# A change to a kernel

A Trainium2 kernel in raw Bass. Each change is traced through the code before it is run; then its result is given, and at the end why.

## The inputs

From the reference program:

~~~python
kernel_name = 'mk_macaron_d2_jaxref_r8_421d48'
~~~

The reference program's inputs, by name, type and shape:

~~~text
L0_attn_hidden_states: float32 [4, 512, 256]
L0_attn_q_w: float32 [256, 256]
L0_attn_q_b: float32 [256]
L0_attn_k_w: float32 [256, 256]
L0_attn_k_b: float32 [256]
L0_attn_v_w: float32 [256, 256]
L0_attn_v_b: float32 [256]
L0_attn_o_w: float32 [256, 256]
L0_attn_o_b: float32 [256]
L0_ffn_router_w: float32 [32, 256]
L0_ffn_gate_w: float32 [32, 96, 256]
L0_ffn_up_w: float32 [32, 96, 256]
L0_ffn_down_w: float32 [32, 256, 96]
L1_attn_D_param: float32 [256]
L1_attn_log_dt: float32 [256]
L1_attn_A_real_log: float32 [256, 8]
L1_attn_A_imag: float32 [256, 8]
L1_attn_C_re: float32 [256, 8]
L1_attn_C_im: float32 [256, 8]
L1_ffn_gate_w: float32 [8, 256]
L1_ffn_shared_wg: float32 [352, 256]
L1_ffn_shared_wu: float32 [352, 256]
L1_ffn_shared_wd: float32 [256, 352]
L1_ffn_exp_wg: float32 [8, 176, 256]
L1_ffn_exp_wu: float32 [8, 176, 256]
L1_ffn_exp_wd: float32 [8, 256, 176]
~~~

## The kernel

This version passes the check below. Parts that the changes do not touch are left out, as marked.

~~~python
from contextlib import ExitStack, nullcontext
from collections import namedtuple
import numpy as np
import concourse.bass as bass
from concourse import mybir
F32 = mybir.dt.float32
F16 = mybir.dt.float16
ALU = mybir.AluOpType
ACT = mybir.ActivationFunctionType
AXX = mybir.AxisListType.X
P = 128
HID = 256
HC = HID // P
NBLK = 4
BLK = 512
TPB = BLK // P
E0, I0, TOP0 = 32, 96, 4
E1, I1, TOP1, SHARED1 = 8, 176, 2, 352
C0 = E0 * I0 // P
C1 = -(-(E1 * I1 + SHARED1) // P)
R1 = E1 + SHARED1 // I1
WCOLS = HC * P + HC * P + HID
QCHUNKS = 2
LATE = C1 + QCHUNKS
UNIT = 1024
UNITS = LATE * WCOLS // UNIT
HEADS, HD = 16, 16
NS4 = 8
EPS = 1e-5
ATT_EPS = 1e-6
XS = 16.0
WS = 64.0
HS = 4.0
XW = 1.0 / (XS * WS)
P_SCALE = HS / (XS * WS)
HALF = 0.5
ROUTE1_SCALE = 2.5
NEVER = -1e30
TAKEN = -3e38
SENT0, SENT1 = 8 - TOP0, 8 - TOP1
LO_ROW = 32
PQB, PDT, PD = 0, 2, 4
PAR, PAI, PCR, PCI = 6, 22, 38, 54
PR0 = 70
PR1 = PR0 + HC * E0
PCOLS = PR1 + HC * E1
Ffn = namedtuple("Ffn", "phase chunks k0 r0 kind late")
def build(nc, x_in, w0_in, late_in, small_in, bias_in, ow_in, pick_in, ident_in, mask_in, routes, out):
    ctx = ExitStack()
    with ctx:
        def sb(name, shape, dt):
            return ctx.enter_context(nc.sbuf_tensor(name, shape, dt))
        def pb(name, shape, dt):
            return ctx.enter_context(nc.psum_tensor(name, shape, dt))
        def sem(name):
            return ctx.enter_context(nc.semaphore(name))
# ... lines 57 to 73 left out
        GH = P // HD
# ... lines 75 to 94 left out
        WORK = 5896
# ... lines 96 to 100 left out
        NSTAGE = 2
        STAGE = 3584
# ... lines 103 to 105 left out
        VW = 2 * (P + 1)
# ... lines 107 to 109 left out
        KR = 2048 + TPB * VW
        k_relu = work[:, KR:KR + 512].rearrange("p (s n) -> p s n", s=2)
        QP = KR + 512
# ... lines 113 to 115 left out
        bias_raw = work[0:64, S4_AT:S4_AT + 3 * HID]
        assert S4_AT + 3 * HID <= WORK and STAGE + UNIT <= S4_AT
        gate_ps = [pb("gate_ps0", [P, 512], F32), pb("gate_ps1", [P, 512], F32)]
        up_ps = [pb("up_ps0", [P, 512], F32), pb("up_ps1", [P, 512], F32)]
# ... lines 120 to 122 left out
        def y_tile(t):
            return y_ps[t // 2][:, (t % 2) * HID:(t % 2 + 1) * HID]
        ld_const = sem("ld_const")
        ld_x0 = sem("ld_x0")
        ld_x1 = sem("ld_x1")
        ld_x23 = sem("ld_x23")
        ld_late = sem("ld_late")
# ... lines 130 to 155 left out
        p_done = sem("p_done")
# ... lines 157 to 159 left out
        down_done = sem("down_done")
        x_done = sem("x_done")
        bias_hi = sem("bias_hi")
        bias_ready = sem("bias_ready")
# ... lines 164 to 177 left out
        s4_ps_done = sem("s4_ps_done")
# ... lines 179 to 183 left out
        FFNS = [Ffn(0, C0, 0, 0, 0, True), Ffn(2, C0, 4 * C0, 4, 0, False),
                Ffn(3, C1, 8 * C0, 8, 1, False), Ffn(5, C1, 8 * C0 + 4 * C1, 12, 1, False)]
        ATT_PHASE, S4_PHASE = 1, 4
        SHAPE = {0: (4, 1, 5), 1: (2, 2, 3)}
        TCH = 4
        for kind, chunks in ((0, C0), (1, C1)):
            ti, tp, ri = SHAPE[kind]
            assert ti * tp == TPB and 1 + ti * TCH + ri + 2 == chunks
        W_HI, W_LO = (w0_hi, w1_hi), (w0_lo, w1_lo)
        late_hi = w1_hi[:, :, :].rearrange("p c n -> p (c n)")
        late_lo = w1_lo[:, :, :].rearrange("p c n -> p (c n)")
        NEXP, NTOP = (E0, E1), (TOP0, TOP1)
        ROWS = (E0, R1)
        RT0 = (0, HC * E0)
        def nxt(b):
            return (b + 1) % NBLK if isinstance(b, int) else (b + 1) & (NBLK - 1)
        def odd(b):
            return b % 2 if isinstance(b, int) else b & 1
        def at(b):
            return b if isinstance(b, int) or b.max_val < NBLK else b & (NBLK - 1)
        def one(ap_index):
            return bass.ds(ap_index, 1)
        def unless_last(eng, b):
            return nullcontext() if isinstance(b, int) else eng.If(b < NBLK - 1)
        def each_block(eng, f, do):
            if f.late:
                do(0, True)
            with eng.Fori(1 if f.late else 0, NBLK) as b:
                do(b, False)
        def route_ahead(eng, f, b, do):
            with unless_last(eng, b):
                do(eng, f, b + 1)
            if f.phase == 2:
                with eng.If(b > NBLK - 2):
                    do(eng, FFNS[2], 0)
        TURN = 2
        ROUTES_AT_START = (0, 5)
        LEAD = 2
        S = {}
        s_at = [0]
        def s4_array(name, n=16):
            S[name] = work[:, S4_AT + s_at[0]:S4_AT + s_at[0] + n]
            s_at[0] += n
# ... lines 227 to 235 left out
        PREP_BANKS = (misc, aux_ps)
        TILE_BANKS = (misc, aux_ps, gate_ps[0], gate_ps[1])
        PAR_A, PAR_T = 2, 10
        def pe_split3(pe, outs, lhs_hi, lhs_lo, rhs_hi, rhs_lo, start, stop, group=True):
            steps = ((lhs_hi, rhs_hi), (lhs_hi, rhs_lo), (lhs_lo, rhs_hi))
            for n, (a, c) in enumerate(steps):
                last = pe.matmul(outs, a, c, start=start and n == 0, stop=stop and n == 2,
                                 skip_group_check=not group)
            return last
        def pe_inner(pe, outs, f, b, c, col):
            hi, lo = W_HI[f.kind], W_LO[f.kind]
            for hc in range(HC):
                a = col + hc * P
                last = pe_split3(pe, outs, hi[:, one(c), a:a + P], lo[:, one(c), a:a + P],
                                 xT_hi[:, hc, one(at(b)), :], xT_lo[:, hc, one(at(b)), :],
                                 hc == 0, hc == HC - 1)
            return last
        def pe_gate_up(pe, f, b, c, par):
            k = f.k0 + b * f.chunks + c
            pe.wait_ge(silu_done, k + 1)
            pe_inner(pe, gate_ps[par][:, :], f, b, c, 0).then_inc(gate_done, 1)
            pe.wait_ge(p_done, k + 1)
            pe_inner(pe, up_ps[par][:, :], f, b, c, HC * P).then_inc(up_done, 1)
        def pe_down(pe, f, b, c, par, first=False, final=False):
            k = f.k0 + b * f.chunks + c
            hi, lo = W_HI[f.kind], W_LO[f.kind]
            w = 2 * HC * P
            if first:
                pe.wait_ge(x_done, 4 * f.phase + b + 4)
            pe.wait_ge(h_lo_done, k + 3)
            for t in range(TPB):
                last = pe_split3(pe, y_tile(t), h_hi[:, par, t * P:(t + 1) * P],
                                 h_lo[:, par, t * P:(t + 1) * P],
                                 hi[:, one(c), w:w + HID], lo[:, one(c), w:w + HID],
                                 first and t % 2 == 0, final, group=False)
            last.then_inc(down_done, 1)
        def pe_transposes(pe, blk, t, slot, routes, bank=misc, banks=1):
            n = TPB * blk + t
            pe.wait_ge(xn_done, n + 1)
            if not (isinstance(n, int) and n < banks):
                pe.wait_ge(xT_lo_done, n + (1 - banks))
            if not (isinstance(routes, int) and routes == 0):
                pe.wait_ge(wT_done, routes)
            for hc in range(HC):
                last = pe.transpose(bank[:, hc * P:(hc + 1) * P], xn[:, slot, hc * P:(hc + 1) * P],
                                    ident[:, :])
            last.then_inc(xT_ps, 1)
        def pe_logits(pe, f, b):
            r, e, o = f.r0 + b, NEXP[f.kind], RT0[f.kind]
            pe.wait_ge(xT_lo_done, TPB * (4 * f.phase + b + 1))
            if not (isinstance(r, int) and r == 0):
                pe.wait_ge(wT_done, r)
            for t in range(TPB):
                for hc in range(HC):
                    last = pe_split3(pe, misc[:, t * e:(t + 1) * e],
                                     xT_hi[:, hc, one(at(b)), t * P:(t + 1) * P],
                                     xT_lo[:, hc, one(at(b)), t * P:(t + 1) * P],
                                     rt_hi[:, o + hc * e:o + (hc + 1) * e],
                                     rt_lo[:, o + hc * e:o + (hc + 1) * e], hc == 0, hc == HC - 1)
            last.then_inc(logits_ps, 1)
        def pe_turn_weights(pe, f, b):
            pe.wait_ge(wf_done, f.r0 + b + 1)
            for t in range(TPB):
                last = pe.transpose(misc[0:ROWS[f.kind], t * P:(t + 1) * P], wf[f.kind][:, t, :], ident[:, :])
            last.then_inc(wT_ps, 1)
        def pe_ffn(pe, f):
            ti, tp, ri = SHAPE[f.kind]
            last_c = f.chunks - 1
            def slot(b, c, par, splitting, turn=False):
                if splitting:
                    pe.wait_ge(w_lo_done, c + 2)
                pe_gate_up(pe, f, b, c + 1, par)
                if turn:
                    route_ahead(pe, f, b, pe_turn_weights)
                pe_down(pe, f, b, c - 1, par, first=isinstance(c, int) and c == 1)
            def do(b, splitting):
                nb = 4 * f.phase + b + 1
                slot(b, 1, 0, splitting)
                with pe.Fori(0, ti) as i:
                    for j in range(TCH):
                        if j == 1:
                            for n in range(tp):
                                pe_transposes(pe, nb, i * tp + n, n, f.r0 + b + 1, PREP_BANKS[n], tp)
                        slot(b, i * TCH + (2 + j), (1 + j) % 2, splitting)
                route_ahead(pe, f, b, pe_logits)
                slot(b, 2 + ti * TCH, 1, splitting)
                for c in range(3 + ti * TCH, last_c):
                    slot(b, c, (c + 1) % 2, splitting, turn=c == last_c - TURN)
                with unless_last(pe, b):
                    pe_gate_up(pe, f, b + 1, 0, 0)
                pe_down(pe, f, b, last_c - 1, 0)
                with unless_last(pe, b):
                    pe_gate_up(pe, f, b + 1, 1, 1)
                pe_down(pe, f, b, last_c, 1, final=True)
            at_start = f.phase in ROUTES_AT_START
            if at_start:
                pe_logits(pe, f, 0)
            if f.late:
                pe.wait_ge(w_lo_done, 1)
            pe_gate_up(pe, f, 0, 0, 0)
            if at_start:
                pe_turn_weights(pe, f, 0)
            if f.late:
                pe.wait_ge(w_lo_done, 2)
            pe_gate_up(pe, f, 0, 1, 1)
            each_block(pe, f, do)
        ATT = 4 * ATT_PHASE
        def pe_project_kv(pe, b, tiles):
# ... lines 344 to 346 left out
            for t in tiles:
                n = TPB * b + t
                if not (isinstance(n, int) and n < 2):
                    pe.wait_ge(k_exp, n - 1)
                pe.matmul(bank[t % 2][:, :], pick[:, 0:P], bias16[:, 0:2 * HID],
# ... lines 352 to 359 left out
        def pe_project_q(pe, b):
            for m in range(HC):
                if m == 1 and not isinstance(b, int):
                    pe.wait_ge(attn_done, TPB * b)
                for hc in range(HC):
                    last = pe_split3(pe, Q_BANKS[m][:, :], w1_hi[:, C1 + hc, m * P:(m + 1) * P],
                                     w1_lo[:, C1 + hc, m * P:(m + 1) * P],
                                     xT_hi[:, hc, one(at(b)), :], xT_lo[:, hc, one(at(b)), :],
                                     hc == 0, hc == HC - 1)
                last.then_inc(q_ps_done, 1)
        Q_BANKS = (up_ps[1], up_ps[0])
        RATIO_BANKS = (up_ps[0], up_ps[1], y_ps[0], y_ps[1])
        TURN_BANKS = (aux_ps, up_ps[0])
        def pe_sums(pe, b):
            pe.wait_ge(k_done, TPB * b + TPB)
            for t in range(TPB):
                for g in range(2):
                    last = pe.matmul(aux_ps[:, g * (P + 1):(g + 1) * (P + 1)],
                                     k_pos[:, t, g * P:(g + 1) * P], v_sb[:, t, g * P:g * P + P + 1],
                                     start=t == 0 and g == 0, stop=t == TPB - 1, skip_group_check=True)
            last.then_inc(sums_ps, 1)
        def pe_ratios(pe, b):
            pe.wait_ge(q_pos_done, 2 * b + 2)
            pe.wait_ge(sums_done, b + 1)
            pe.wait_ge(x_done, b + ATT + 4)
            for t in range(TPB):
                for g in range(2):
                    o = g * (P + GH)
                    last = pe.matmul(RATIO_BANKS[t][:, o:o + P + GH], q_pos[:, g, t * P:(t + 1) * P],
                                     kvz[:, g, :], start=True, stop=True)
                last.then_inc(ratio_ps, 1)
        def pe_turn_ratios(pe, b, t):
            n = TPB * b + t
            pe.wait_ge(ratio_done, n + 1)
            if t >= 2:
                pe.wait_ge(attn_done, n - 1)
            for g in range(2):
                last = pe.transpose(TURN_BANKS[t % 2][:, g * P:(g + 1) * P],
                                    ratio[:, t % 2, g * P:(g + 1) * P], ident[:, :])
            last.then_inc(attn_ps, 1)
        def pe_output(pe, b):
            pe.wait_ge(attn_done, TPB * b + TPB)
            for t in range(TPB):
                pe.matmul(y_tile(t), pick[:, P:2 * P], bias16[:, 2 * HID:3 * HID],
                          start=True, stop=False)
                for g in range(2):
                    last = pe.matmul(y_tile(t), attn[:, g, t * P:(t + 1) * P], o_w[:, g, :],
                                     start=False, stop=g == 1)
            last.then_inc(o_ps_done, 1)
# ... lines 409 to 424 left out
            last = NBLK - 1
            pe_sums(pe, last)
            pe_logits(pe, f_next, 0)
            pe_ratios(pe, last)
            for t in range(TPB):
                pe_turn_ratios(pe, last, t)
            pe_turn_weights(pe, f_next, 0)
            pe_output(pe, last)
        def pe_s4(pe):
            base = 4 * S4_PHASE
            pe.wait_ge(taps_done, 1)
            for b in range(NBLK):
                if b < NBLK - 1:
                    for t in range(TPB):
                        pe_transposes(pe, base + b + 1, t, t % 2, 12, TILE_BANKS[t], TPB)
                pe.wait_ge(xT_lo_done, TPB * (b + base + 1))
                pe.wait_ge(x_done, b + base + (3 if b else 4))
                for t in range(TPB):
                    for hc in range(HC):
                        o = (t % 2) * HID + hc * P
                        for lag in range(b + 1):
                            last = pe_split3(pe, S4_Y[b % 2][t // 2][:, o:o + P],
                                             xT_hi[:, hc, b - lag, t * P:(t + 1) * P],
                                             xT_lo[:, hc, b - lag, t * P:(t + 1) * P],
                                             diag_hi[:, lag, hc, :], diag_lo[:, lag, hc, :],
                                             lag == 0, lag == b)
                last.then_inc(s4_ps_done, 1)
            for t in range(TPB):
                pe_transposes(pe, base + NBLK, t, t % 2, 12, TILE_BANKS[t], TPB)
        @block.tensor
        def _(pe):
            pe.wait_ge(ld_const, CONSTS)
            pe.wait_ge(ready, 1)
            for t in range(TPB):
                pe_transposes(pe, 0, t, t % 2, 0, TILE_BANKS[t], TPB)
            pe_ffn(pe, FFNS[0])
            pe.wait_ge(w_lo_done, C0 + UNITS)
            pe_attention(pe, FFNS[1])
            pe_ffn(pe, FFNS[1])
            pe_ffn(pe, FFNS[2])
            pe_s4(pe)
            pe_ffn(pe, FFNS[3])
        def act_silu(a, f, b, c, par):
            k = f.k0 + b * f.chunks + c
            a.wait_ge(gate_done, k + 1)
            a.wait_ge(q_done, k + 1)
            a.activation(silu[:, par, :], gate_ps[par][:, :], ACT.Silu, scale=XW).then_inc(silu_done, 1)
        def act_h_hi(a, f, b, c, par):
            k = f.k0 + b * f.chunks + c
            a.wait_ge(q_done, k + 3)
            a.wait_ge(down_done, k + 1)
            a.activation(h_hi[:, par, :], qbuf[:, par, :], ACT.Copy).then_inc(h_hi_done, 1)
        def act_chunk(a, f, b, c, par):
            act_silu(a, f, b, c, par)
            act_h_hi(a, f, b, c, par)
        def act_xT_hi(a, blk, dst, t, bank=misc):
            n = TPB * blk + t
            a.wait_ge(xT_ps, n + 1)
            a.activation(xT_hi[:, :, one(dst), bass.ds(t * P, P)].rearrange("p h o n -> p h (o n)"),
                         bank[:, 0:HID].rearrange("p (h n) -> p h n", h=HC), ACT.Copy).then_inc(xT_hi_done, 1)
        def act_route_exp(a, f, b):
            a.wait_ge(shifted, f.r0 + b + 1)
            if f.kind == 0:
                a.activation(ex[:, :, :], wf[0][:, :, :], ACT.Exp).then_inc(expd, 1)
            else:
                a.activation(ex[:, :, 0:E1], lb[1][:, :, 0:E1], ACT.Exp, scale=-1.0).then_inc(expd, 1)
        def act_weights_T(a, f, b):
            r, rows = f.r0 + b, ROWS[f.kind]
            a.wait_ge(wT_ps, r + 1)
            if not (isinstance(r, int) and r == 0):
                a.wait_ge(wT_out, 16 * r)
            a.activation(wT[0:rows, :], misc[0:rows, 0:BLK], ACT.Copy).then_inc(wT_done, 1)
        def act_weights_hi(a, n, s):
            a.wait_ge(ld_w[s], (n - s) * (16 // NSTAGE) + 16)
            a.activation(w0_hi[:, one(n), :], stage[:, s, :], ACT.Copy, scale=WS).then_inc(w_hi_done, 1)
        def act_load_weights(a, n, s):
            a.wait_ge(w_lo_done, n - 1)
            a.dma_start(stage[:, s, :], w0_in[one(n)].rearrange("o p n -> (o p) n")).then_inc(ld_w[s], 16)
        def act_load_late(a, n):
            a.wait_ge(w_lo_done, n + C0)
            a.dma_start(stage_late, late_in[one(n)].rearrange("o p n -> (o p) n")).then_inc(ld_late, 16)
        def act_late(a, n):
            a.wait_ge(ld_late, n * 16 + 16)
            a.activation(late_hi[:, bass.ds(n * UNIT, UNIT)], stage_late, ACT.Copy,
                         scale=WS).then_inc(w_hi_done, 1)
        def act_ffn(a, f):
            ti, tp, ri = SHAPE[f.kind]
            def do(b, splitting):
                nb = 4 * f.phase + b + 1
                def slot(c, par, split=True, turn=False, late=None):
                    act_silu(a, f, b, c + 1, par)
                    if splitting and split:
                        act_weights_hi(a, c + LEAD, 1 - par)
                    if late is not None:
                        act_late(a, late)
                    if turn:
                        route_ahead(a, f, b, act_weights_T)
                    act_h_hi(a, f, b, c + 1, par)
                    if splitting and (not isinstance(c, int) or c + 4 < C0):
                        act_load_weights(a, c + 4, 1 - par)
                slot(1, 0)
                if splitting:
                    a.dma_start(x[:, 2 * TPB:, :], x_in[:, 2 * TPB:, :]).then_inc(ld_x23, 16)
                with a.Fori(0, ti) as i:
                    if f.late and not splitting:
                        act_load_late(a, b * ti + i - ti)
                    for j in range(TCH):
                        if j == 2:
                            for n in range(tp):
                                act_xT_hi(a, nb, nxt(b), i * tp + n, PREP_BANKS[n])
                        is_late = f.late and not splitting and j == TCH - 1
                        slot(i * TCH + (2 + j), (1 + j) % 2, late=b * ti + i - ti if is_late else None)
                route_ahead(a, f, b, act_route_exp)
                slot(2 + ti * TCH, 1)
                for c in range(3 + ti * TCH, f.chunks - 1):
                    slot(c, (c + 1) % 2, c < f.chunks - 2, turn=c == f.chunks - 1 - TURN)
                with unless_last(a, b):
                    act_chunk(a, f, b + 1, 0, 0)
                    act_chunk(a, f, b + 1, 1, 1)
            at_start = f.phase in ROUTES_AT_START
            if f.late:
                act_weights_hi(a, 0, 0)
                act_weights_hi(a, 1, 1)
                act_load_weights(a, 2, 0)
            if at_start:
                act_route_exp(a, f, 0)
            if f.late:
                act_load_weights(a, 3, 1)
                act_weights_hi(a, 2, 0)
            act_silu(a, f, 0, 0, 0)
            if at_start:
                act_weights_T(a, f, 0)
            act_silu(a, f, 0, 1, 1)
            if f.late:
                act_load_weights(a, 4, 0)
            act_h_hi(a, f, 0, 0, 0)
            act_h_hi(a, f, 0, 1, 1)
            each_block(a, f, do)
        def act_project_kv(a, b, tiles):
            for t in tiles:
                n = TPB * b + t
                a.wait_ge(kv_ps_done, n + 1)
                if not (isinstance(b, int) and b == 0):
                    a.wait_ge(sums_ps, b)
                bank = gate_ps[t % 2]
                a.activation(k_pos[:, t, :], bank[:, 0:HID], ACT.Exp, scale=XW)
                if not (isinstance(n, int) and n < 2):
                    a.wait_ge(k_done, n - 1)
                a.activation(k_relu[:, t % 2, :], bank[:, 0:HID], ACT.Relu, scale=XW)
                a.activation(v_sb[:, t, :].rearrange("p (g n) -> p g n", g=2)[:, :, 0:P],
                             bank[:, HID:2 * HID].rearrange("p (g n) -> p g n", g=2), ACT.Copy,
                             scale=XW).then_inc(k_exp, 1)
                act_xT_hi(a, b + (ATT + 1), nxt(b), t)
        def act_project_q(a, b):
            for m in range(HC):
                bias = small[:, PQB + m:PQB + m + 1]
                a.wait_ge(q_ps_done, 2 * b + m + 1)
                a.activation(q_pos[:, m, :], Q_BANKS[m][:, :], ACT.Exp, scale=XW, bias=bias)
                if not (isinstance(b, int) and b + m == 0):
                    a.wait_ge(q_pos_done, 2 * b + m)
                a.activation(q_relu, Q_BANKS[m][:, :], ACT.Relu, scale=XW, bias=bias).then_inc(q_exp, 1)
        def act_turned(a, b, tiles):
            for t in tiles:
                a.wait_ge(attn_ps, TPB * b + t + 1)
                a.wait_ge(o_ps_done, b + 1)
                a.activation(attn[:, :, t * P:(t + 1) * P],
                             TURN_BANKS[t % 2][:, 0:HID].rearrange("p (g n) -> p g n", g=2),
                             ACT.Copy).then_inc(attn_done, 1)
        def act_attention(a, f_next):
            act_project_kv(a, 0, range(TPB))
            act_project_q(a, 0)
            with a.Fori(0, NBLK - 1) as b:
                act_project_kv(a, b + 1, (0, 1, 2))
                act_turned(a, b, (0, 1))
                act_project_kv(a, b + 1, (3,))
                act_turned(a, b, (2, 3))
                act_project_q(a, b + 1)
            act_route_exp(a, f_next, 0)
            act_turned(a, NBLK - 1, range(TPB))
            act_weights_T(a, f_next, 0)
        def act_s4(a):
            base = 4 * S4_PHASE
            with a.Fori(0, NBLK) as b:
                for t in range(TPB):
                    act_xT_hi(a, b + base + 1, nxt(b), t, TILE_BANKS[t])
        @block.scalar
        def _(a):
            for s in (silu_done, h_hi_done):
                a.sem_inc(s, 2)
            a.sem_inc(o_ps_done, 1)
            a.wait_ge(ld_const, CONSTS)
            a.activation(S["dt"], small[:, PDT:PDT + HC], ACT.Exp).then_inc(par_act, 1)
            a.activation(S["are"], small[:, PAR:PAR + 16], ACT.Exp).then_inc(par_act, 1)
            a.wait_ge(par_pool, PAR_A)
            a.activation(S["th"], S["a"], ACT.Tanh, scale=0.5).then_inc(par_act, 1)
            a.wait_ge(par_pool, PAR_T)
            a.activation(S["sin"], S["ang"], ACT.Sin).then_inc(par_act, 1)
            a.activation(S["sh"], S["ang"], ACT.Sin, scale=0.5).then_inc(par_act, 1)
            for t in range(TPB):
                act_xT_hi(a, 0, 0, t, TILE_BANKS[t])
            act_ffn(a, FFNS[0])
            act_attention(a, FFNS[1])
            act_ffn(a, FFNS[1])
            act_ffn(a, FFNS[2])
            act_s4(a)
            act_ffn(a, FFNS[3])
        class Chain:
            def __init__(self, eng, s, base):
                self.eng, self.s, self.n = eng, s, base
            def step(self, ins):
                ins.then_inc(self.s, 1)
                self.n = self.n + 1
            def then(self, ins):
                self.step(ins)
                self.eng.wait_ge(self.s, self.n)
            def then_alone(self, ins):
                self.then(ins)
                self.eng.sem_inc(waited, 1)
        def dve_stats(v, blk, src):
            ch = Chain(v, stats, blk * 4)
            if not (isinstance(blk, int) and blk == 0):
                v.wait_ge(x_done, blk + 1)
            for t in range(TPB):
                ins = v.bn_stats(bn[:, t, :], x[:, one(src * TPB + t), :])
            ch.then_alone(ins)
            for t in range(TPB):
                ins = v.bn_aggr(mv[:, t, :], bn[:, t, :])
            ch.then(ins)
            ch.step(v.tensor_copy(mean[:, one(odd(blk)), :], mv[:, :, 0].unsqueeze(1)))
            ch.step(v.tensor_scalar(ve[:, one(odd(blk)), :], mv[:, :, 1].unsqueeze(1), EPS, 1.0 / (XS * XS), ALU.add,
                                  ALU.mult))
        def dve_normalise(v, blk, src, t, slot, slots=2):
            n = TPB * blk + t
            v.wait_ge(rstd_done, blk + 1)
            mean_flat = mean[:, :, :].rearrange("p s t -> p (s t)")
            rstd_flat = rstd[:, :, :].rearrange("p s t -> p (s t)")
            if not (isinstance(n, int) and n < slots):
                v.wait_ge(xT_ps, n + (1 - slots))
            v.tensor_scalar(xn[:, slot, :], x[:, one(src * TPB + t), :], mean_flat[:, one(odd(blk) * TPB + t)],
                            rstd_flat[:, one(odd(blk) * TPB + t)], ALU.subtract, ALU.mult).then_inc(xn_done, 1)
        def dve_xT_lo(v, blk, dst, t, bank=misc):
            n = TPB * blk + t
            v.wait_ge(xT_hi_done, n + 1)
            sl = (slice(None), slice(None), one(dst), bass.ds(t * P, P))
            v.tensor_tensor(xT_lo[sl].rearrange("p h o n -> p h (o n)"),
                            bank[:, 0:HID].rearrange("p (h n) -> p h n", h=HC),
                            xT_hi[sl].rearrange("p h o n -> p h (o n)"),
                            ALU.subtract).then_inc(xT_lo_done, 1)
        def dve_tiles(v, blk, src, banks=(misc,) * TPB):
            dve_normalise(v, blk, src, 0, 0)
            for t in range(TPB):
                if t + 1 < TPB:
                    dve_normalise(v, blk, src, t + 1, (t + 1) % 2)
                dve_xT_lo(v, blk, src, t, banks[t])
        def route_steps(kind):
            return 7 if kind == 0 else 10
        def dve_route_choose(v, f, b):
            e, k, kind = NEXP[f.kind], NTOP[f.kind], f.kind
            rl = b + (4 if f.phase in (2, 5) else 0)
            ch = Chain(v, route_dve[kind], rl * route_steps(kind))
            v.wait_ge(logits_ps, f.r0 + b + 1)
            ch.then_alone(v.tensor_scalar(lb[kind][:, :, 0:e], misc[:, 0:TPB * e].rearrange("p (t e) -> p t e", t=TPB),
                                    XW, None, ALU.mult))
            for t in range(TPB):
                ins = v.max(m8[:, t, :], lb[kind][:, t, 0:e])
            ch.then(ins)
            if kind == 0:
                v.tensor_tensor(wf[0][:, :, :], lb[0][:, :, 0:e],
                                m8[:, :, 0:1].to_broadcast([P, TPB, e]), ALU.subtract).then_inc(shifted, 1)
            else:
                v.tensor_scalar(m8[:, :, 6:8], m8[:, :, 6:8], 1.0, None, ALU.mult).then_inc(shifted, 1)
            ch.then_alone(v.tensor_copy(top[kind][:, :, 0:k], m8[:, :, 0:k]))
            for t in range(TPB):
                ins = v.match_replace(rb[kind][:, t, :], top[kind][:, t, :], lb[kind][:, t, :], TAKEN)
            ch.step(ins)
        def dve_route_weigh(v, f, b):
            e, kind = NEXP[f.kind], f.kind
            rl = b + (4 if f.phase in (2, 5) else 0)
            ch = Chain(v, route_dve[kind], rl * route_steps(kind) + 4)
            v.wait_ge(route_dve[kind], ch.n)
            v.wait_ge(expd, f.r0 + b + 1)
            prob = ex[:, :, 0:e]
            if kind == 1:
                ch.then(v.tensor_scalar(prob, prob, 1.0, None, ALU.add))
                ch.then(v.reciprocal(prob, prob))
            w = wf[kind][:, :, 0:e]
            ch.then(v.scalar_tensor_tensor(w, rb[kind][:, :, 0:e], TAKEN, prob, ALU.is_equal, ALU.mult))
            ch.then(v.tensor_reduce(rsum[:, :], w, AXX, ALU.add))
            if kind == 1:
                ch.then(v.tensor_scalar(rsum[:, :], rsum[:, :], 1e-20, None, ALU.add))
            ch.then(v.reciprocal(rrec[:, :], rsum[:, :]))
            v.scalar_tensor_tensor(w, w, HALF * (1.0 if kind == 0 else ROUTE1_SCALE),
                                   rrec[:, :].unsqueeze(2).to_broadcast([P, TPB, e]), ALU.mult,
                                   ALU.mult).then_inc(wf_done, 1)
        def dve_h_lo(v, f, b, c, par):
            v.wait_ge(h_hi_done, f.k0 + b * f.chunks + c + 3)
            v.tensor_tensor(h_lo[:, par, :], qbuf[:, par, :], h_hi[:, par, :],
                            ALU.subtract).then_inc(h_lo_done, 1)
        def dve_chunk(v, f, b, c, par, lo=True, split=None, late=None):
            k = f.k0 + b * f.chunks + c
            v.wait_ge(silu_done, k + 3)
            v.wait_ge(up_done, k + 1)
            v.scalar_tensor_tensor(silu[:, par, :], up_ps[par][:, :], P_SCALE, silu[:, par, :], ALU.mult,
                                   ALU.mult).then_inc(p_done, 1)
            if split is not None:
                dve_weights_lo(v, split, 1 - par)
            if late is not None:
                dve_late(v, late)
            v.wait_ge(p_done, k + 3)
            v.wait_ge(ld_wrow[par], 16 * k + (32 - 16 * par))
            v.wait_ge(h_hi_done, k + 1)
            v.tensor_tensor(qbuf[:, par, :], silu[:, par, :], wrow[:, par, :], ALU.mult).then_inc(q_done, 1)
            if lo:
                dve_h_lo(v, f, b, c - 1, 1 - par)
        def dve_add_y(v, phase, b, scale, banks=y_ps):
            for m in range(2):
                xs = x[:, bass.ds(b * TPB + 2 * m, 2), :].rearrange("p t n -> p (t n)")
                ins = v.scalar_tensor_tensor(xs, banks[m][:, :], scale, xs, ALU.mult, ALU.add)
            ins.then_inc(x_done, 1)
        def dve_weights_lo(v, n, s):
            v.wait_ge(w_hi_done, n + 1)
            v.scalar_tensor_tensor(w0_lo[:, one(n), :], stage[:, s, :], WS, w0_hi[:, one(n), :],
                                   ALU.mult, ALU.subtract).then_inc(w_lo_done, 1)
        def dve_late(v, n):
            v.wait_ge(w_hi_done, n + (C0 + 1))
            at_n = bass.ds(n * UNIT, UNIT)
            v.scalar_tensor_tensor(late_lo[:, at_n], stage_late, WS, late_hi[:, at_n],
                                   ALU.mult, ALU.subtract).then_inc(w_lo_done, 1)
        def dve_ffn(v, f):
            ti, tp, ri = SHAPE[f.kind]
            def do(b, splitting):
                nb = 4 * f.phase + b + 1
                def slot(c, par, split=True, late=None):
                    dve_chunk(v, f, b, c + 1, par, split=c + LEAD if splitting and split else None, late=late)
                slot(1, 0)
                with v.Fori(0, ti) as i:
                    for j in range(TCH):
                        if j == 0:
                            for n in range(tp):
                                dve_normalise(v, nb, nxt(b), i * tp + n, n, tp)
                        if j == 2:
                            for n in range(tp):
                                dve_xT_lo(v, nb, nxt(b), i * tp + n, PREP_BANKS[n])
                        is_late = f.late and not splitting and j == TCH - 1
                        slot(i * TCH + (2 + j), (1 + j) % 2, late=b * ti + i - ti if is_late else None)
                route_ahead(v, f, b, dve_route_choose)
                slot(2 + ti * TCH, 1)
                route_ahead(v, f, b, dve_route_weigh)
                slot(3 + ti * TCH, 0)
                if f.late and splitting:
                    v.wait_ge(ld_x23, 16)
                dve_stats(v, nb + 1, nxt(nxt(b)))
                for c in range(4 + ti * TCH, f.chunks - 1):
                    slot(c, (c + 1) % 2, c < f.chunks - 2)
                with unless_last(v, b):
                    dve_chunk(v, f, b + 1, 0, 0)
                    dve_chunk(v, f, b + 1, 1, 1)
                if not isinstance(b, int):
                    with v.If(b > NBLK - 2):
                        dve_h_lo(v, f, b, f.chunks - 1, 1)
                        if f.phase == 0:
                            dve_attention_ahead(v)
                v.wait_ge(down_done, f.k0 + b * f.chunks + (f.chunks + 2))
                dve_add_y(v, f.phase, b, 1.0 / (HS * WS))
            at_start = f.phase in ROUTES_AT_START
            if f.late:
                dve_weights_lo(v, 0, 0)
                dve_weights_lo(v, 1, 1)
            if at_start:
                dve_route_choose(v, f, 0)
            if f.late:
                dve_weights_lo(v, 2, 0)
            if at_start:
                dve_route_weigh(v, f, 0)
            dve_chunk(v, f, 0, 0, 0, lo=False)
            dve_chunk(v, f, 0, 1, 1)
            each_block(v, f, do)
        def dve_project_kv(v, b, tiles):
            blk = b + (ATT + 1)
            for t in tiles:
                n = TPB * b + t
                v.wait_ge(k_exp, n + 1)
                v.scalar_tensor_tensor(k_pos[:, t, :], k_pos[:, t, :], 1.0, k_relu[:, t % 2, :],
                                       ALU.min, ALU.add).then_inc(k_done, 1)
                dve_xT_lo(v, blk, nxt(b), t)
                if t + 2 < TPB:
                    dve_normalise(v, blk, nxt(b), t + 2, t % 2)
            if tiles[-1] == TPB - 1:
                dve_stats(v, blk + 1, nxt(nxt(b)))
        def dve_project_q(v, b):
            for m in range(HC):
                v.wait_ge(q_exp, 2 * b + m + 1)
                v.scalar_tensor_tensor(q_pos[:, m, :], q_pos[:, m, :], 1.0, q_relu, ALU.min,
                                       ALU.add).then_inc(q_pos_done, 1)
        def dve_sums(v, b):
            v.wait_ge(sums_ps, b + 1)
            w = P + 1
            heads = mask[:, :].rearrange("p (h d) -> p h d", d=HD)[:, :, 0]
            v.tensor_tensor(kvz[:, 0, 0:P], aux_ps[:, 0:P], mask[:, :], ALU.mult)
            v.tensor_scalar(kvz[:, 0, P:], heads, aux_ps[:, P:w], None, ALU.mult)
            v.tensor_tensor(kvz[:, 1, 0:P], aux_ps[:, w + 1:2 * w], mask[:, :], ALU.mult)
            v.tensor_scalar(kvz[:, 1, P:], heads, aux_ps[:, w:w + 1], None,
                            ALU.mult).then_inc(sums_done, 1)
        def dve_ratios(v, b):
            for t in range(TPB):
                n = TPB * b + t
                ps = RATIO_BANKS[t][:, 0:2 * (P + GH)].rearrange("p (g n) -> p g n", g=2)
                v.wait_ge(ratio_ps, n + 1)
                v.tensor_scalar(zr[:, t, :, :], ps[:, :, P:], ATT_EPS, None, ALU.add).then_inc(den_inv, 1)
                v.wait_ge(den_inv, 2 * n + 1)
                v.reciprocal(zr[:, t, :, :], zr[:, t, :, :]).then_inc(den_inv, 1)
# ... lines 836 to 844 left out
        def dve_output(v, b):
            v.wait_ge(o_ps_done, b + 2)
            dve_add_y(v, ATT_PHASE, b, 1.0)
        def dve_attention_ahead(v):
            v.wait_ge(ld_att, 64)
            v.tensor_copy(bias16[:, :], bias_raw).then_inc(bias_hi, 1)
            v.wait_ge(bias_hi, 1)
            v.tensor_tensor(bias16[LO_ROW:2 * LO_ROW, :], bias_raw[LO_ROW:2 * LO_ROW, :],
                            bias16[LO_ROW:2 * LO_ROW, :], ALU.subtract).then_inc(bias_ready, 1)
            for t in range(2):
                dve_normalise(v, ATT + 1, 1, t, t)
        def dve_attention(v, f_next):
            for t in range(TPB):
                v.memset(v_sb[:, t, P:P + 1], 1.0)
            dve_project_kv(v, 0, range(TPB))
            dve_project_q(v, 0)
            with v.Fori(0, NBLK - 1) as b:
                for t in range(2):
                    dve_normalise(v, b + (ATT + 2), nxt(b + 1), t, t)
                dve_sums(v, b)
                dve_project_kv(v, b + 1, (0, 1))
                dve_ratios(v, b)
                dve_project_kv(v, b + 1, (2, 3))
                dve_project_q(v, b + 1)
                dve_output(v, b)
            last = NBLK - 1
            dve_sums(v, last)
            dve_route_choose(v, f_next, 0)
            dve_ratios(v, last)
            dve_route_weigh(v, f_next, 0)
            dve_output(v, last)
        def dve_s4(v):
            base = 4 * S4_PHASE
            def add(b):
                v.wait_ge(s4_ps_done, b + 1)
                dve_add_y(v, S4_PHASE, b, XW, S4_Y[b % 2])
            for b in range(NBLK):
                if b < NBLK - 1:
                    dve_tiles(v, base + b + 1, b + 1, TILE_BANKS)
                    dve_stats(v, base + b + 2, (b + 2) % NBLK)
                add(b)
            dve_stats(v, base + NBLK + 1, 1)
            dve_tiles(v, base + NBLK, 0, TILE_BANKS)
        @block.vector
        def _(v):
            for s in (p_done, q_done, h_lo_done):
                v.sem_inc(s, 2)
            v.sem_inc(down_done, 2)
            ch = Chain(v, dve_init, 0)
            ch.step(v.memset(mhalf[:, :], -0.5))
            for s, (e, k) in enumerate(((E0, TOP0), (E1, TOP1))):
                ch.step(v.memset(lb[s][:, :, e:e + 8 - k], NEVER))
                ch.step(v.memset(top[s][:, :, k:8], NEVER))
            ch.step(v.memset(wf[1][:, :, E1:R1], HALF))
            v.wait_ge(ld_const, CONSTS)
            ch.then(v.tensor_scalar(rt_hi[:, :], small[:, PR0:PCOLS], WS, None, ALU.mult))
            ch.then(v.scalar_tensor_tensor(rt_lo[:, :], small[:, PR0:PCOLS], WS, rt_hi[:, :], ALU.mult,
                                           ALU.subtract))
            v.sem_inc(ready, 1)
            v.wait_ge(ld_x0, 16)
            dve_stats(v, 0, 0)
            v.sem_inc(x_done, NBLK)
            dve_tiles(v, 0, 0, TILE_BANKS)
            v.wait_ge(ld_x1, 16)
            dve_stats(v, 1, 1)
            dve_ffn(v, FFNS[0])
            dve_attention(v, FFNS[1])
            dve_ffn(v, FFNS[1])
            dve_ffn(v, FFNS[2])
            dve_s4(v)
            dve_ffn(v, FFNS[3])
        def pool_s4_angles(v):
            ch = Chain(v, par_pool, 0)
            tt = v.tensor_tensor
            v.wait_ge(par_act, 2)
            dtb = S["dt"].unsqueeze(2).to_broadcast([P, HC, NS4])
            ch.then(v.tensor_scalar(S["aren"], S["are"], -1.0, None, ALU.mult))
            ch.then(tt(per_state(S["a"]), per_state(S["aren"]), dtb, ALU.mult))
            assert ch.n == PAR_A
            ch.then(tt(per_state(S["ang0"]), per_state(small[:, PAI:PAI + 16]), dtb, ALU.mult))
            magic = 12582912.0
            ch.then(v.tensor_scalar(S["turn"], S["ang0"], 1.0 / (2 * np.pi), magic, ALU.mult, ALU.add))
            ch.then(v.tensor_scalar(S["turn"], S["turn"], magic, None, ALU.subtract))
            c1 = 6.28125
            c2 = 2 * np.pi - c1
            for part in (c1, c2):
                ch.then(v.tensor_scalar(S["t1"], S["turn"], part, None, ALU.mult))
                ch.then(tt(S["ang0"], S["ang0"], S["t1"], ALU.subtract))
            ch.then(v.tensor_scalar(S["ang"], S["ang0"], 3.1415925, -3.1415925, ALU.min, ALU.max))
            assert ch.n == PAR_T
        def per_state(ap):
            return ap.rearrange("p (h n) -> p h n", h=HC)
        def pool_s4_taps(v):
            ch = Chain(v, par_pool, PAR_T)
            tt = v.tensor_tensor
            ai = small[:, PAI:PAI + 16]
            def inverse(ap):
                ch.then(tt(ap, ap, minus1[:, :], ALU.pow))
            v.wait_ge(par_act, 5)
            ch.then(v.tensor_scalar(S["omt"], S["th"], -1.0, 1.0, ALU.mult, ALU.add))
            inverse(S["omt"])
            ch.then(v.tensor_scalar(S["t1"], S["th"], 2.0, None, ALU.mult))
            ch.then(tt(S["em1"], S["t1"], S["omt"], ALU.mult))
            ch.then(v.tensor_scalar(S["ea"], S["em1"], 1.0, None, ALU.add))
            ch.then(v.tensor_scalar(S["t1"], S["sh"], -2.0, None, ALU.mult))
            ch.then(tt(S["cm1"], S["t1"], S["sh"], ALU.mult))
            ch.then(v.tensor_scalar(S["cos"], S["cm1"], 1.0, None, ALU.add))
            ch.then(tt(S["wre"], S["ea"], S["cos"], ALU.mult))
            ch.then(tt(S["wim"], S["ea"], S["sin"], ALU.mult))
            ch.then(tt(S["t1"], S["em1"], S["cos"], ALU.mult))
            ch.then(tt(S["ere"], S["t1"], S["cm1"], ALU.add))
            def product(re, im, are, aim, bre, bim):
                ch.then(tt(S["t1"], aim, bim, ALU.mult))
                ch.then(tt(S["t2"], are, bre, ALU.mult))
                ch.then(tt(re, S["t2"], S["t1"], ALU.subtract))
                ch.then(tt(S["t1"], are, bim, ALU.mult))
                ch.then(tt(S["t2"], aim, bre, ALU.mult))
                ch.then(tt(im, S["t2"], S["t1"], ALU.add))
# ... lines 963 to 965 left out
            inverse(S["inv"])
            ch.then(v.tensor_scalar(S["nim"], ai, -1.0, None, ALU.mult))
            product(S["fre"], S["fim"], S["ere"], S["wim"], S["aren"], S["nim"])
            ch.then(tt(S["fre"], S["fre"], S["inv"], ALU.mult))
            ch.then(tt(S["fim"], S["fim"], S["inv"], ALU.mult))
            product(S["cre"], S["cim"], small[:, PCR:PCR + 16], small[:, PCI:PCI + 16], S["fre"], S["fim"])
            for lag in range(NBLK):
# ... lines 973 to 976 left out
                ch.then(tt(kc.unsqueeze(2), halves[:, :, 0:1], halves[:, :, 1:2], ALU.add))
                ch.then(v.tensor_scalar(kc, kc, 2.0 * WS, None, ALU.mult))
                if lag == 0:
                    ch.then(v.tensor_scalar(S["t1"][:, 0:HC], small[:, PD:PD + HC], WS, None, ALU.mult))
                    ch.then(tt(kc, kc, S["t1"][:, 0:HC], ALU.add))
                for hc in range(HC):
                    ch.then(v.tensor_scalar(S["diag"], ident[:, :], kc[:, hc:hc + 1], None, ALU.mult))
                    ch.then(v.tensor_copy(diag_hi[:, lag, hc, :], S["diag"]))
                    ch.then(tt(diag_lo[:, lag, hc, :], S["diag"], diag_hi[:, lag, hc, :], ALU.subtract))
# ... lines 986 to 991 left out
        def _(pool):
            def rsqrt(blk):
                pool.wait_ge(stats, 4 * blk + 4)
                pool.tensor_tensor(rstd[:, one(odd(blk)), :], ve[:, one(odd(blk)), :], mhalf[:, :].unsqueeze(1), ALU.pow).then_inc(rstd_done, 1)
            pool.memset(minus1[:, :], -1.0)
            pool.wait_ge(ld_const, CONSTS)
            pool_s4_angles(pool)
            pool.wait_ge(dve_init, 6)
            rsqrt(0)
            rsqrt(1)
            pool_s4_taps(pool)
            with pool.Fori(2, NBLK * 6 + 2) as i:
                rsqrt(i)
        PERIOD, EPERIOD = 6, 8
        assert PERIOD * P == EPERIOD * I0 and C0 % PERIOD == 0
        def pieces_of(c, inner):
            first = c * P // inner
            rows = min(P, (first + 1) * inner - c * P)
            return [(first, rows), (first + 1, P - rows)] if rows < P else [(first, P // 2)] * 2
        @block.sync
        def _(sp):
            sp.dma_start(small[:, :], small_in).then_inc(ld_const, 16)
            sp.dma_start(x[:, 0:TPB, :], x_in[:, 0:TPB, :]).then_inc(ld_x0, 16)
            sp.dma_start(ident[:, :], ident_in).then_inc(ld_const, 16)
            for s in range(NSTAGE):
                sp.dma_start(stage[:, s, :], w0_in[s]).then_inc(ld_w[s], 16)
            sp.dma_start(x[:, TPB:2 * TPB, :], x_in[:, TPB:2 * TPB, :]).then_inc(ld_x1, 16)
            sp.dma_start(o_w[:, :, :], ow_in).then_inc(ld_att, 16)
            sp.dma_start(mask[:, :], mask_in).then_inc(ld_att, 16)
            sp.dma_start(pick[:, :], pick_in).then_inc(ld_att, 16)
            def wait_alone(s, value):
                sp.wait_ge(s, value)
                sp.sem_inc(waited_sp, 1)
            def spread(f, b, c, par, pieces):
                k = f.k0 + b * f.chunks + c
                wait_alone(q_done, k + 1)
                first = 0
                for e, count in pieces:
                    row = routes[one(odd(b)), one(e), :].rearrange("o p n -> (o p) n")
                    sp.dma_start(wrow[first:first + count, par, :], row.to_broadcast([count, BLK])).then_inc(
                        ld_wrow[par], 16)
                    first += count
            for f in FFNS:
                with sp.Fori(0, NBLK) as b:
                    r = f.r0 + b
                    wait_alone(wT_done, r + 1)
                    sp.dma_start(routes[one(odd(b)), 0:ROWS[f.kind], :].rearrange("o p n -> (o p) n"),
                                 wT[0:ROWS[f.kind], :]).then_inc(wT_out, 16)
                    wait_alone(wT_out, 16 * r + 16)
                    if f.kind == 0:
                        with sp.Fori(0, C0 // PERIOD) as i:
                            for c in range(PERIOD):
                                pieces = [(i * EPERIOD + e, n) for e, n in pieces_of(c, I0)]
                                spread(f, b, i * PERIOD + c, c % 2, pieces)
                    else:
                        for c in range(C1):
                            spread(f, b, c, c % 2, [(min(e, R1 - 1), n) for e, n in pieces_of(c, I1)])
                if f.late:
                    sp.wait_ge(taps_done, 1)
                    sp.dma_start(bias_raw, bias_in.to_broadcast([64, 3 * HID])).then_inc(ld_att, 16)
            base = 4 * 5 + 4
            with sp.Fori(0, NBLK) as b:
                sp.wait_ge(x_done, b + base + 1)
                sp.dma_start(out[:, bass.ds(b * TPB, TPB), :], x[:, bass.ds(b * TPB, TPB), :]).then_inc(
                    stored, 16)
            sp.wait_ge(stored, 16 * NBLK)
CONSTS = 32
def kernel(**inputs):
# ... lines 1060 to 1065 left out
    def chunks_of_rows(w, n):
        pad = _np.zeros((n * P - w.shape[0], w.shape[1]), w.dtype)
        w = _np.concatenate([w, pad], 0).reshape(n, P, HC, P)
        return w.transpose(0, 3, 2, 1).reshape(n, P, HC * P)
    def chunks_of_down(w, n):
        pad = _np.zeros((n * P - w.shape[0], w.shape[1]), w.dtype)
        return _np.concatenate([w, pad], 0).reshape(n, P, HID)
    def rows(w):
        return w.reshape(-1, w.shape[-1])
# ... lines 1075 to 1081 left out
    qkv = _np.concatenate([a["L0_attn_q_w"].T, a["L0_attn_k_w"].T, a["L0_attn_v_w"].T], 1).reshape(HC, P, 3 * HID)
    late = _np.concatenate([w1, qkv], 0).transpose(1, 0, 2).reshape(P, UNITS, UNIT).transpose(1, 0, 2)
    def halves(v):
        v = v.reshape(HC, P, -1)
        return v.transpose(1, 0, 2).reshape(P, -1)
# ... lines 1087 to 1097 left out
    xin = a["L0_attn_hidden_states"].reshape(NBLK * TPB, P, HID).transpose(1, 0, 2)
    given = dict(x=xin, w0=w0, late=late, small=small, bias=bias, ow=ow, pick=pick, ident=ident, mask=mask)
    nc = _bacc.Bacc("TRN2", target_bir_lowering=False, num_devices=1)
    arrays = {f"{n}_dram": _np.ascontiguousarray(v) for n, v in given.items()}
    d = {n: nc.dram_tensor(f"{n}_dram", arrays[f"{n}_dram"].shape,
                           _mybir.dt.from_np(arrays[f"{n}_dram"].dtype), kind="ExternalInput").ap()
         for n in given}
    routes = nc.dram_tensor("routes_dram", (2, E0, BLK), F32, kind="Internal").ap()
    out = nc.dram_tensor("out_0_dram", (P, NBLK * TPB, HID), F32, kind="ExternalOutput").ap()
    build(nc, d["x"], d["w0"], d["late"], d["small"], d["bias"], d["ow"], d["pick"], d["ident"],
          d["mask"], routes, out)
    r = _run(nc, [arrays], core_ids=[0])
    return r.results[0]["out_0_dram"].transpose(1, 0, 2).reshape(NBLK, BLK, HID)
~~~

## The check

Each version is built for the chip and then run in the instruction-level simulator with its race detector on. The run must end, and the outputs must be finite and agree with the reference within bounds. A version can fail by a data race, a semaphore race, a deadlock, NaN or inf, wrong values, a read of memory that it has not written, or a refusal by the build. The simulator fills memory that was never written with NaN and refuses most reads of bytes that still belong to an earlier tile.

## Change 1, to the kernel above

~~~diff
--- before.py
+++ after.py
@@ -305,9 +305,9 @@
                 if splitting:
                     pe.wait_ge(w_lo_done, c + 2)
                 pe_gate_up(pe, f, b, c + 1, par)
+                pe_down(pe, f, b, c - 1, par, first=isinstance(c, int) and c == 1)
                 if turn:
                     route_ahead(pe, f, b, pe_turn_weights)
-                pe_down(pe, f, b, c - 1, par, first=isinstance(c, int) and c == 1)
             def do(b, splitting):
                 nb = 4 * f.phase + b + 1
                 slot(b, 1, 0, splitting)
@@ -544,16 +544,18 @@
             at_start = f.phase in ROUTES_AT_START
             if f.late:
                 act_weights_hi(a, 0, 0)
-                act_weights_hi(a, 1, 1)
-                act_load_weights(a, 2, 0)
             if at_start:
                 act_route_exp(a, f, 0)
             if f.late:
+                act_weights_hi(a, 1, 1)
+                act_load_weights(a, 2, 0)
+            act_silu(a, f, 0, 0, 0)
+            if f.late:
                 act_load_weights(a, 3, 1)
-                act_weights_hi(a, 2, 0)
-            act_silu(a, f, 0, 0, 0)
             if at_start:
                 act_weights_T(a, f, 0)
+            if f.late:
+                act_weights_hi(a, 2, 0)
             act_silu(a, f, 0, 1, 1)
             if f.late:
                 act_load_weights(a, 4, 0)
@@ -722,12 +724,12 @@
                             ALU.subtract).then_inc(h_lo_done, 1)
         def dve_chunk(v, f, b, c, par, lo=True, split=None, late=None):
             k = f.k0 + b * f.chunks + c
+            if split is not None:
+                dve_weights_lo(v, split, 1 - par)
             v.wait_ge(silu_done, k + 3)
             v.wait_ge(up_done, k + 1)
             v.scalar_tensor_tensor(silu[:, par, :], up_ps[par][:, :], P_SCALE, silu[:, par, :], ALU.mult,
                                    ALU.mult).then_inc(p_done, 1)
-            if split is not None:
-                dve_weights_lo(v, split, 1 - par)
             if late is not None:
                 dve_late(v, late)
             v.wait_ge(p_done, k + 3)
@@ -789,13 +791,16 @@
             at_start = f.phase in ROUTES_AT_START
             if f.late:
                 dve_weights_lo(v, 0, 0)
-                dve_weights_lo(v, 1, 1)
             if at_start:
                 dve_route_choose(v, f, 0)
             if f.late:
-                dve_weights_lo(v, 2, 0)
+                dve_weights_lo(v, 1, 1)
             if at_start:
                 dve_route_weigh(v, f, 0)
+            if f.late:
+                dve_weights_lo(v, 2, 0)
+                v.wait_ge(ld_x1, 16)
+                dve_stats(v, 1, 1)
             dve_chunk(v, f, 0, 0, 0, lo=False)
             dve_chunk(v, f, 0, 1, 1)
             each_block(v, f, do)
@@ -882,9 +887,10 @@
                 if b < NBLK - 1:
                     dve_tiles(v, base + b + 1, b + 1, TILE_BANKS)
                     dve_stats(v, base + b + 2, (b + 2) % NBLK)
+                else:
+                    dve_tiles(v, base + NBLK, 0, TILE_BANKS)
                 add(b)
             dve_stats(v, base + NBLK + 1, 1)
-            dve_tiles(v, base + NBLK, 0, TILE_BANKS)
         @block.vector
         def _(v):
             for s in (p_done, q_done, h_lo_done):
@@ -905,8 +911,6 @@
             dve_stats(v, 0, 0)
             v.sem_inc(x_done, NBLK)
             dve_tiles(v, 0, 0, TILE_BANKS)
-            v.wait_ge(ld_x1, 16)
-            dve_stats(v, 1, 1)
             dve_ffn(v, FFNS[0])
             dve_attention(v, FFNS[1])
             dve_ffn(v, FFNS[1])
~~~

### Trace

1. The hunks, in order.
 - `slot` in `pe_ffn`: `pe_down` moves ahead of `pe_turn_weights` (y_ps, misc; h_lo_done, wf_done, wT_ps).
 - ACT start of `act_ffn`: `act_route_exp` moves before unit 1's split, `act_silu` 0 before load 3, and unit 2's split after `act_weights_T` (stage, w0_hi; w_hi_done, w_lo_done).
 - `dve_chunk`: `dve_weights_lo` moves ahead of the silu_done and up_done waits.
 - DVE start of `dve_ffn`: splits interleave with routing, and `dve_stats(v, 1, 1)` moves here from the block start (bn, mv, mean, ve; stats).
 - `dve_s4`: `dve_tiles(v, base + NBLK, 0, TILE_BANKS)` moves from after `add(3)` to before it (xn, xT_lo, TILE_BANKS, S4_Y).

2. PE slot. Phase 0 turns at c = 23 - 2 = 21, and ACT agrees. `pe_down(20)` waits `h_lo_done, k + 3`; that value comes from `dve_chunk(21)` in DVE slot 20, which needs ACT's `act_h_hi(20)` from slot 19. Neither stands behind `act_weights_T` of slot 21. ACT then waits on wT_ps, which PE posts after the down product. No cycle forms.

3. ACT and DVE start. Could they wait on each other? ACT order: hi 0, exp, hi 1, load 2 (w_lo_done 1), silu 0, load 3 (w_lo_done 2), weights_T, hi 2, silu 1, load 4 (w_lo_done 3). DVE order: lo 0, choose, lo 1 (w_hi_done 2), weigh (expd 1), lo 2 (w_hi_done 3), stats, chunk 0. PE: logits, gate 0 after w_lo_done 1, turn after wf_done 1, gate 1 after w_lo_done 2. Choose needs only logits, so exp proceeds; hi 1 frees lo 1; weigh frees the turn; weights_T then hi 2 frees lo 2. Every wait has an earlier producer. Stage slot 0 is refilled by load 2 after `w_lo_done, n - 1` = 1, and by load 4 at 3, so both readers are finished.

4. `dve_stats(1)`: x_done is already 4 against a wait of 2. The `then_alone` on the last `bn_stats` waits stats ≥ 5, covering all four increments of block 0 before mv is rewritten. Block 1's rstd is first used in `dve_normalise` inside the loop, with a wait on rstd_done. Pool's `rsqrt(1)` merely waits longer.

5. `dve_chunk`, slot c: `dve_weights_lo(c+2)` waits `w_hi_done, n + 1`, which ACT posts after `act_silu(c+1)`. That silu needs gate c+1 (w_lo_done c+2, posted in DVE's previous slot) and q_done k+1 (two chunks behind). First trip c = 1: unit 3's load was issued at w_lo_done 2. Middle c = 10: unit 12's load follows h_hi 9, needing q 9 from DVE slot 8. Last split c = 21: unit 23, whose split precedes weights_T on ACT. The moved wait closes no cycle.

6. `dve_s4`, last trip b = 3. Does the tile work block the PE it waits for? PE's matmuls for b = 3 wait `x_done` ≥ 3 + 16 + 3 = 22; x_done is 20 on entry and 23 after add(2). They also need xT_lo_done 80, posted by the tiles of b = 2. PE then transposes block 20, so DVE's xT_hi_done wait is met. Overwriting xT block 0 comes after the PE transposes, hence after the lag-3 matmuls: the Trainium skill states MATMULs start and complete in program order. x rows 0 to 3 already hold add(0).

7. What did the old order provide afterwards? FFN phase 5 begins with `pe_logits`, waiting xT_lo_done ≥ 4 * 21 = 84. Formerly that value came after `add(3)`; now it comes before. PE next runs `pe_gate_up` for chunk 0: silu_done ≥ k0 + 1 and p_done ≥ k0 + 1 hold, since each equals k0 + 2. It then writes `up_ps[0]`. Only `pe_down` waits `x_done` ≥ 24, which add(3) posts.

8. Which banks does add(3) read? `S4_Y[1]`, whose definition is left out. misc, aux_ps and gate_ps are TILE_BANKS, so of the named PSUM banks up_ps and y_ps remain. `pe_s4` waits x_done 20, 20, 21, 22: the special 4 at b = 0 demands phase 3's final y add, which fits S4_Y[0] being y_ps. up_ps would not need it, since PE's final down product already waits for h_lo, after the last up read on DVE. That inference leaves S4_Y[1] as up_ps.

9. With that, DVE's add(3) read of up_ps[0] and PE's phase 5 write have no ordering wait. The Trainium skill says PE and VectorE on one bank and quadrant at once is a collision, not arbitrated. The logits may delay PE, but delay is not order. Were the pair reversed, `x_done` 24 would close it.

10. Startup and split moves close. The deciding risk is the lost ordering of add(3) before phase 5's up product, inferred from the waits with the bank list itself unseen. The forecast is a data race on an up_ps bank.

Verdict before the run: it fails with a data race (chance of passing: 27 in 100).

### Result

The version failed with a data race.

~~~text
PsumBankConflict: PSUM bank conflict (core 0): PE WRITE(up_ps0) and the earlier DVE READ(up_ps0) both use PSUM bank 2, partitions 0-31, and nothing orders them: the earlier instruction is DVE instruction #1507 and engine PE is only synchronized with DVE instructions through #1506.
Prior Instruction I-8368 : DVE TensorScalarPtr wait:S[s4_ps_done]>=4 out=[dt.float32@x_set+3072:[[4096, 128], [1, 512]]] in=[dt.float32@up_ps0_set:[[512, 128], [1, 512]], 0.0009765625, dt.float32@x_set+3072:[[4096, 128], [1, 512]]] op0=AluOpType.mult reverse0=False op1=AluOpType.add reverse1=False apply_transpose=False is_tensor_scalar_addr=False is_scalar_tensor_tensor=True is_tensor_tensor_scan=False negate_second_output=False 
Current Instruction I-3779 :  PE Matmult wait:S[p_done]>=249 out=[dt.float32@up_ps0_set:[[512, 128], [1, 512]]] in=[dt.float16@xT_hi_set:[[4096, 128], [1, 512]], dt.float16@w1_hi_set+256:[[12288, 128], [1, 128]]] start_tensor_calc=True stop_tensor_calc=False tile_size=(128, 128) tile_position=(0, 0) 
~~~

## Trying a fix

Steps 7 to 9 found this: I-8368, DVE #1507 at `x_set+3072`, is `add(3)`'s first read of `up_ps0`; I-3779, waiting `p_done` 249, is phase 5's first up write. PE must wait `x_done` 24, after the logits so the early tiles stay useful.

~~~diff
--- before.py
+++ after.py
@@ -331,4 +331,5 @@
             if at_start:
                 pe_logits(pe, f, 0)
+                pe.wait_ge(x_done, 4 * f.phase + 4)
             if f.late:
                 pe.wait_ge(w_lo_done, 1)
~~~

In phase 5 the wait is for 24, posted by the second add of `add(3)`, so both reads precede the up writes, including the likely one of `up_ps[1]`. `add(3)` needs only `s4_ps_done` 4 and the tiles, both before this wait, so no cycle forms. In phase 0 the value is 4, given by `v.sem_inc(x_done, NBLK)`. A fault later in phase 5 could still be hidden, but phase 3 ran the same chunk code without one. Chance of passing: 93 in 100.

The patched version passed the check.

The run confirms that the added wait closes the message's conflict; the patched version was not run on a chip. It cures the fault and keeps every moved line, though no run tested a hunk alone. It gives up the overlap of `add(3)` with gate 0, which writes `gate_ps[0]`; a wait between gate and up in `pe_gate_up`, which was not run, would spare that. In phase 0 `xT_lo_done` 4 already implies it. That the second add reads `up_ps[1]` rests on left-out lines.

## Why change 1 failed

The deciding rule is the PSUM page's of the Trainium skill: accesses by two engines to one bank and quadrant have to be ordered. Before the change the tiles followed `add(3)`, so the logits' wait on `xT_lo_done` ≥ 84 implied its reads.

The results on a chip would be harmed if the two met: by that page the hardware does not arbitrate, and colliding readers mostly get wrong data. Whether the two meet on a chip was not tested.

The trace in hindsight. The forecast was right. Step 7 decided it, with the bank that step 8 inferred.

Step 8 rested on the left-out `S4_Y` and inferred up_ps from the x_done waits; the message settles it for up_ps0, since the read with b = 3, m = 0 is of that bank. Steps 2 to 5 on the startup, split and turn moves are supported by the patched version, which keeps those moves and passed the check.

To carry over. When work that posts a semaphore is moved ahead of a PSUM access on the same engine, check whether another engine's later access to that bank and quadrant relied on that semaphore to imply the first access, and which remaining wait, if any, still covers it.
